# Building the residual rows of `out` inside the time-mix phase: input copy and x2 accumulation moved there, with the x2 scratch tensor removed

A Trainium2 kernel in raw Bass, reviewed for correctness before it was run.

## The reference

~~~python
import numpy as np
import jax
import jax.numpy as jnp
def _softmax(x, axis=-1):
    return jax.nn.softmax(x, axis=axis)
def _gelu(x):
    return jax.nn.gelu(x, approximate=True)
def _silu(x):
    return jax.nn.silu(x)
def _sigmoid(x):
    return jax.nn.sigmoid(x)
def _layernorm(x, axis=-1, eps=1e-05):
    m = jnp.mean(x, axis=axis, keepdims=True)
    v = jnp.var(x, axis=axis, keepdims=True)
    return (x - m) / jnp.sqrt(v + eps)
def _scatter_add(tgt, idx, src, axis=0):
    return tgt.at[idx].add(src)
def _segment_sum(src, seg, n):
    return jax.ops.segment_sum(src, seg, n)
kernel_name = 'mk_prb_d1_jaxref_r4_c1c510'
def setup_inputs(seed: int=0):
    np.random.seed(seed)
    _w = jnp.asarray
    def _L0_attn_setup():
        import jax, jax.numpy as jnp
        import numpy as np
        EPS = 1e-12
        def _ln(x, g, b):
            m = x.mean(-1, keepdims=True)
            v = x.var(-1, keepdims=True)
            return (x - m) / jnp.sqrt(v + EPS) * g + b
        def _shift(x):
            return jnp.pad(x[:, :-1], ((0, 0), (1, 0), (0, 0)))
        key = jax.random.key(seed)
        ks = jax.random.split(key, 20)
        B, T, H = (4, 512, 512)
        I = 4 * H
        f32 = jnp.float32
        def gamma(k):
            return 1.0 + 0.1 * jax.random.normal(k, (H,), f32)
        def beta(k):
            return 0.1 * jax.random.normal(k, (H,), f32)
        def w(k, i, o):
            return 0.02 * jax.random.normal(k, (i, o), f32)
        return {'x': jax.random.normal(ks[0], (B, T, H), f32), 'ln1_g': gamma(ks[1]), 'ln1_b': beta(ks[2]), 'ln2_g': gamma(ks[3]), 'ln2_b': beta(ks[4]), 'tm_g': gamma(ks[5]), 'tm_b': beta(ks[6]), 'time_decay': -(0.2 + jax.random.uniform(ks[7], (H,), f32)), 'time_first': jax.random.uniform(ks[8], (H,), f32), 'Wk': w(ks[9], H, H), 'Wv': w(ks[10], H, H), 'Wr': w(ks[11], H, H), 'Wo': w(ks[12], H, H), 'bo': jnp.zeros((H,), f32), 'cm_g': gamma(ks[13]), 'cm_b': beta(ks[14]), 'Wck': w(ks[15], H, I), 'Wcv': w(ks[16], I, H), 'Wcr': w(ks[17], H, H)}
    _L0_attn_in = _L0_attn_setup()
    def _L0_ffn_setup():
        import jax, jax.numpy as jnp
        import numpy as np
        B, S, HID = (2, 512, 512)
        NUM_HEADS = 16
        HEAD_DIM = HID // NUM_HEADS
        NUM_EXPERTS = 8
        TOP_K = 2
        INTER = 1024
        EPS = 1e-05
        def _rmsnorm(x, w, eps=EPS):
            return x * jax.lax.rsqrt(jnp.mean(x * x, axis=-1, keepdims=True) + eps) * w
        def _moe(x_flat, Wr, Wg, Wu, Wd):
            T = x_flat.shape[0]
            logits = x_flat @ Wr.T
            top_logits, top_idx = jax.lax.top_k(logits, TOP_K)
            probs = jax.nn.softmax(top_logits, axis=-1)
            cw = jnp.zeros((T, NUM_EXPERTS), x_flat.dtype)
            cw = cw.at[jnp.arange(T)[:, None], top_idx].add(probs)
            hg = jnp.einsum('eih,th->eti', Wg, x_flat)
            hu = jnp.einsum('eih,th->eti', Wu, x_flat)
            y = jnp.einsum('ehi,eti->eth', Wd, jax.nn.silu(hg) * hu)
            return jnp.einsum('eth,te->th', y, cw)
        key = jax.random.key(seed)
        ks = jax.random.split(key, 12)
        sd_h = 1.0 / np.sqrt(HID)
        sd_i = 1.0 / np.sqrt(INTER)
        return {'x': jax.random.normal(ks[0], (B, S, HID), jnp.float32), 'Wq': jax.random.normal(ks[1], (HID, HID), jnp.float32) * sd_h, 'Wk': jax.random.normal(ks[2], (HID, HID), jnp.float32) * sd_h, 'Wv': jax.random.normal(ks[3], (HID, HID), jnp.float32) * sd_h, 'Wo': jax.random.normal(ks[4], (HID, HID), jnp.float32) * sd_h, 'w_ln1': jnp.ones((HID,), jnp.float32), 'w_ln2': jnp.ones((HID,), jnp.float32), 'Wr': jax.random.normal(ks[5], (NUM_EXPERTS, HID), jnp.float32) * sd_h, 'Wg': jax.random.normal(ks[6], (NUM_EXPERTS, INTER, HID), jnp.float32) * sd_h, 'Wu': jax.random.normal(ks[7], (NUM_EXPERTS, INTER, HID), jnp.float32) * sd_h, 'Wd': jax.random.normal(ks[8], (NUM_EXPERTS, HID, INTER), jnp.float32) * sd_i}
    _L0_ffn_in = _L0_ffn_setup()
    _d = {'L0_attn_x': _L0_attn_in['x'], 'L0_attn_ln1_g': _L0_attn_in['ln1_g'], 'L0_attn_ln1_b': _L0_attn_in['ln1_b'], 'L0_attn_ln2_g': _L0_attn_in['ln2_g'], 'L0_attn_ln2_b': _L0_attn_in['ln2_b'], 'L0_attn_tm_g': _L0_attn_in['tm_g'], 'L0_attn_tm_b': _L0_attn_in['tm_b'], 'L0_attn_time_decay': _L0_attn_in['time_decay'], 'L0_attn_time_first': _L0_attn_in['time_first'], 'L0_attn_Wk': _L0_attn_in['Wk'], 'L0_attn_Wv': _L0_attn_in['Wv'], 'L0_attn_Wr': _L0_attn_in['Wr'], 'L0_attn_Wo': _L0_attn_in['Wo'], 'L0_attn_bo': _L0_attn_in['bo'], 'L0_attn_cm_g': _L0_attn_in['cm_g'], 'L0_attn_cm_b': _L0_attn_in['cm_b'], 'L0_attn_Wck': _L0_attn_in['Wck'], 'L0_attn_Wcv': _L0_attn_in['Wcv'], 'L0_attn_Wcr': _L0_attn_in['Wcr'], 'L0_ffn_Wq': _L0_ffn_in['Wq'], 'L0_ffn_Wk': _L0_ffn_in['Wk'], 'L0_ffn_Wv': _L0_ffn_in['Wv'], 'L0_ffn_Wo': _L0_ffn_in['Wo'], 'L0_ffn_w_ln1': _L0_ffn_in['w_ln1'], 'L0_ffn_w_ln2': _L0_ffn_in['w_ln2'], 'L0_ffn_Wr': _L0_ffn_in['Wr'], 'L0_ffn_Wg': _L0_ffn_in['Wg'], 'L0_ffn_Wu': _L0_ffn_in['Wu'], 'L0_ffn_Wd': _L0_ffn_in['Wd']}
    _x0 = _d['L0_attn_x']
    _d['L0_attn_x'] = jax.random.normal(jax.random.fold_in(jax.random.key(seed), 1), (4, 512, 512), dtype=_x0.dtype)
    del _x0
    return _d
def reference(L0_attn_x, L0_attn_ln1_g, L0_attn_ln1_b, L0_attn_ln2_g, L0_attn_ln2_b, L0_attn_tm_g, L0_attn_tm_b, L0_attn_time_decay, L0_attn_time_first, L0_attn_Wk, L0_attn_Wv, L0_attn_Wr, L0_attn_Wo, L0_attn_bo, L0_attn_cm_g, L0_attn_cm_b, L0_attn_Wck, L0_attn_Wcv, L0_attn_Wcr, L0_ffn_Wq, L0_ffn_Wk, L0_ffn_Wv, L0_ffn_Wo, L0_ffn_w_ln1, L0_ffn_w_ln2, L0_ffn_Wr, L0_ffn_Wg, L0_ffn_Wu, L0_ffn_Wd):
    def _L0_attn_ref(x, ln1_g, ln1_b, ln2_g, ln2_b, tm_g, tm_b, time_decay, time_first, Wk, Wv, Wr, Wo, bo, cm_g, cm_b, Wck, Wcv, Wcr):
        import jax, jax.numpy as jnp
        import numpy as np
        EPS = 1e-12
        def _ln(x, g, b):
            m = x.mean(-1, keepdims=True)
            v = x.var(-1, keepdims=True)
            return (x - m) / jnp.sqrt(v + EPS) * g + b
        def _shift(x):
            return jnp.pad(x[:, :-1], ((0, 0), (1, 0), (0, 0)))
        B, T, H = x.shape
        x1 = _ln(x, ln1_g, ln1_b)
        xln = _ln(x1, tm_g, tm_b)
        xs = _shift(xln)
        mix = xln * time_first + xs * (1.0 - time_first)
        v = xln @ Wv
        r = jax.nn.sigmoid(mix @ Wr)
        dec = jnp.exp(time_decay[None, :] * (T - 1 - jnp.arange(T))[:, None])
        vmix = jnp.einsum('bth,th->bh', v, dec)[:, None, :]
        time_out = r * (vmix @ Wo + bo)
        x2 = x + time_out
        xc = _ln(_ln(x2, ln2_g, ln2_b), cm_g, cm_b)
        xcs = _shift(xc)
        kc = jnp.square(jax.nn.relu(xcs @ Wck))
        vc = kc @ Wcv
        rc = jax.nn.sigmoid(xc @ Wcr)
        return x2 + rc * vc
    def _L0_ffn_ref(x, Wq, Wk, Wv, Wo, w_ln1, w_ln2, Wr, Wg, Wu, Wd):
        import jax, jax.numpy as jnp
        import numpy as np
        B, S, HID = (2, 512, 512)
        NUM_HEADS = 16
        HEAD_DIM = HID // NUM_HEADS
        NUM_EXPERTS = 8
        TOP_K = 2
        INTER = 1024
        EPS = 1e-05
        def _rmsnorm(x, w, eps=EPS):
            return x * jax.lax.rsqrt(jnp.mean(x * x, axis=-1, keepdims=True) + eps) * w
        def _moe(x_flat, Wr, Wg, Wu, Wd):
            T = x_flat.shape[0]
            logits = x_flat @ Wr.T
            top_logits, top_idx = jax.lax.top_k(logits, TOP_K)
            probs = jax.nn.softmax(top_logits, axis=-1)
            cw = jnp.zeros((T, NUM_EXPERTS), x_flat.dtype)
            cw = cw.at[jnp.arange(T)[:, None], top_idx].add(probs)
            hg = jnp.einsum('eih,th->eti', Wg, x_flat)
            hu = jnp.einsum('eih,th->eti', Wu, x_flat)
            y = jnp.einsum('ehi,eti->eth', Wd, jax.nn.silu(hg) * hu)
            return jnp.einsum('eth,te->th', y, cw)
        b, s, hid = x.shape
        residual = x
        xn = _rmsnorm(x, w_ln1)
        q = (xn @ Wq.T).reshape(b, s, NUM_HEADS, HEAD_DIM)
        k = (xn @ Wk.T).reshape(b, s, NUM_HEADS, HEAD_DIM)
        v = (xn @ Wv.T).reshape(b, s, NUM_HEADS, HEAD_DIM)
        scale = 1.0 / np.sqrt(HEAD_DIM)
        attn = jnp.einsum('bqhd,bkhd->bhqk', q, k) * scale
        causal = jnp.tril(jnp.ones((s, s), bool))
        attn = jnp.where(causal[None, None], attn, -jnp.inf)
        attn = jax.nn.softmax(attn, axis=-1)
        h = jnp.einsum('bhqk,bkhd->bqhd', attn, v).reshape(b, s, hid)
        x = residual + h @ Wo.T
        residual = x
        xn = _rmsnorm(x, w_ln2)
        moe_out = _moe(xn.reshape(-1, hid), Wr, Wg, Wu, Wd).reshape(b, s, hid)
        return residual + moe_out
    x = L0_attn_x
    xn = _layernorm(x, axis=-1)
    x = x + _L0_attn_ref(xn, L0_attn_ln1_g, L0_attn_ln1_b, L0_attn_ln2_g, L0_attn_ln2_b, L0_attn_tm_g, L0_attn_tm_b, L0_attn_time_decay, L0_attn_time_first, L0_attn_Wk, L0_attn_Wv, L0_attn_Wr, L0_attn_Wo, L0_attn_bo, L0_attn_cm_g, L0_attn_cm_b, L0_attn_Wck, L0_attn_Wcv, L0_attn_Wcr) + _L0_ffn_ref(xn, L0_ffn_Wq, L0_ffn_Wk, L0_ffn_Wv, L0_ffn_Wo, L0_ffn_w_ln1, L0_ffn_w_ln2, L0_ffn_Wr, L0_ffn_Wg, L0_ffn_Wu, L0_ffn_Wd)
    return x
_drawn_inputs = setup_inputs
def setup_inputs(seed=0):
    import zlib
    import numpy as np
    out = dict(_drawn_inputs(seed))
    spreads = {'L0_attn_bo': (0.0, 0.494), 'L0_ffn_w_ln1': (1.0, 0.6), 'L0_ffn_w_ln2': (1.0, 0.6)}
    factors = {'L0_attn_ln1_g': 8.0,
     'L0_attn_ln1_b': 6.775,
     'L0_attn_ln2_g': 8.0,
     'L0_attn_ln2_b': 8.0,
     'L0_attn_tm_g': 8.0,
     'L0_attn_tm_b': 5.715,
     'L0_attn_time_decay': 4.97,
     'L0_attn_time_first': 8.0,
     'L0_attn_Wr': 6.826,
     'L0_attn_cm_g': 8.0,
     'L0_attn_cm_b': 8.0,
     'L0_attn_Wcr': 6.846}
    for name, (base, spread) in spreads.items():
        noise = np.random.default_rng([zlib.crc32(name.encode()), seed]).standard_normal(out[name].shape)
        drawn = base * np.exp(spread * noise) if base else spread * noise
        out[name] = jnp.asarray(drawn.astype(out[name].dtype))
    for name, factor in factors.items():
        out[name] = (out[name] * factor).astype(out[name].dtype)
    return out
~~~

## The kernel before

This version passed the check below.

Parts that the change does not touch are left out, as marked.

~~~python
from contextlib import ExitStack
import concourse.bass as bass
from concourse import mybir
F32 = mybir.dt.float32
F32R = mybir.dt.float32r
BF16 = mybir.dt.bfloat16
ALU = mybir.AluOpType
ACT = mybir.ActivationFunctionType
AX = mybir.AxisListType
P = 128
B, S, H = 4, 512, 512
TT = S // P
HC = H // P
HEADS, HD = 16, 32
E = 8
I_CM = 2048
I_MOE = 1024
CH = 256
CK = CH // P
CHUNKS_E = I_MOE // CH
T_ALL = B * TT
TILE = 256
TP = TILE // P
UNITS = (2 * B * S - E) // P + E
WIDES = 16
NARROWS = UNITS - TP * WIDES
TILES = WIDES + NARROWS
TURN_SUBS = 2 * TP + 1
MAX_UNITS = B * S // P
ROUTE = 2 * TT * E + 2 * TT
TOKENS = B * S
SUBS = (NARROWS + 1) * TURN_SUBS
I32 = mybir.dt.int32
NEG = -1.0e30
LN_EPS = 1e-5
LN12_EPS = 1e-12
RMS_EPS = 1e-5
QK_SCALE = HD ** -0.5
# ... lines 39 to 44 left out
def time_mix_phase(nc, psum, ident, d):
    MOMENTS, AFFINE = 2 * TT + 2, 2 * TT
    FIRST = MOMENTS + 1
    STATS_A = FIRST + AFFINE + MOMENTS
    STATS_C = 2 * MOMENTS + AFFINE
    signals = []
    with ExitStack() as ctx:
        def sb(name, shape, dt=F32):
            return ctx.enter_context(nc.sbuf_tensor("tm_" + name, shape, dt))
        def sem(name):
            signals.append(nc.alloc_semaphore(name="tm_" + name))
            return signals[-1]
        with ExitStack() as shared:
            w_stage = shared.enter_context(nc.sbuf_tensor("tm_w_stage", [P, 3, HC * H], F32))
# ... lines 59 to 73 left out
        x_in = sb("x_in", [P, TT, H])
        xn = sb("xn", [P, TT, H])
        t1 = sb("t1", [P, TT, H])
        xT = sb("xT", [P, HC, S + 2])
# ... lines 78 to 81 left out
        m_lo = sb("m_lo", [P, HC, S], F32R)
        x2 = sb("x2", [P, TT, H])
        xc_hi = sb("xc_hi", [P, HC, S], F32R)
        xc_lo = sb("xc_lo", [P, HC, S], F32R)
        vmix = sb("vmix", [P, HC])
        A, A_TWICE, C = range(3)
# ... lines 88 to 112 left out
        v_done = sem("v_done")
        vmix_step = sem("vmix_step")
        r_done = sem("r_done")
        r_ready = sem("r_ready")
        res_loaded = sem("res_loaded")
        x2_step = sem("x2_step")
        xc_hi_ready = sem("xc_hi_ready")
        xc_lo_ready = sem("xc_lo_ready")
        rc_done = sem("rc_done")
        rc_ready = sem("rc_ready")
        xn_out = sem("xn_out")
        x2_out = sem("x2_out")
        xc_out = sem("xc_out")
        rc_out = sem("rc_out")
        N_CONST = 6
        CONSTS = HC + 4
        R = TT + 1
        tokens = "(j p) h -> p j h"
        block = ctx.enter_context(nc.Block())
        @block.sync
        def _(sp):
            def load_x(b):
                sp.dma_start(x_in[:, :, :], d["x"][b].rearrange(tokens, p=P)).then_inc(x_loaded, 16)
            def xn_rows_out(b):
                sp.wait_ge(xn_ready, b * TT + TT)
                sp.dma_start(d["xn"][b].rearrange(tokens, p=P), xn[:, :, :]).then_inc(xn_out, 16)
            def xc_halves_out(b):
                sp.wait_ge(xc_hi_ready, b * HC + HC)
                sp.dma_start(d["xc_hi"][b], xc_hi[:, :, :].bitcast(F32)).then_inc(xc_out, 16)
                sp.wait_ge(xc_lo_ready, b * HC + HC)
                sp.dma_start(d["xc_lo"][b], xc_lo[:, :, :].bitcast(F32)).then_inc(xc_out, 16)
            def sequence(b, before, more, more2):
                sp.wait_ge(xn_out, b * 16 + 16)
                sp.dma_start(xn_res[:, :, :], d["xn"][b].rearrange(tokens, p=P)).then_inc(res_loaded, 16)
                if more:
                    xn_rows_out(b + 1)
                if more2:
                    sp.wait_ge(stat[A], (b + 1) * STATS_A + FIRST + TT)
                    load_x(b + 2)
                sp.wait_ge(x2_step, b * 2 * TT + 2 * TT)
                sp.dma_start(d["x2"][b].rearrange(tokens, p=P), x2[:, :, :]).then_inc(x2_out, 16)
                if before:
                    xc_halves_out(b - 1)
            load_x(0)
            sp.dma_start(vecs[:, :, :], d["vecs"]).then_inc(const_in, 16)
            for n in range(4):
                sp.dma_start(rows[:, n, :], d["rows"][n:n + 1, :].partition_broadcast(P)).then_inc(const_in, 16)
            sp.dma_start(bo_row[:, :], d["rows"][4:5, :]).then_inc(const_in, 16)
            for n in range(3):
                sp.dma_start(w_stage[:, n, :], d["w_tm"][n]).then_inc(w_in, 16)
            sp.dma_start(wo[:, :, :], d["w_tm"][3].rearrange("p (k n) -> p k n", k=HC)).then_inc(res_loaded, 16)
            xn_rows_out(0)
            sp.wait_ge(stat[A], FIRST + TT)
            load_x(1)
            sp.wait_ge(res_loaded, 16)
            sp.wait_ge(consts_ready, CONSTS)
            sp.wait_ge(w_lo_ready, 3)
            sequence(0, False, True, True)
            with sp.Fori(1, B - 2) as b:
                sequence(b, True, True, True)
            sequence(B - 2, True, True, False)
            sequence(B - 1, True, False, False)
            xc_halves_out(B - 1)
            sp.wait_ge(w_in, 16 * 3)
            sp.wait_ge(xn_out, 16 * B)
            sp.wait_ge(x2_out, 16 * B)
            sp.wait_ge(xc_out, 32 * (B + 1))
            sp.wait_ge(rc_out, 16 * (B + TT))
        @block.gpsimd
        def _(pool):
            pool.iota(steps_left[:, :], [[-1, S]], base=S - 1, channel_multiplier=0,
                      allow_small_or_imprecise_dtypes=True).then_inc(steps_ready, 1)
            pool.memset(minus_half[:, :, :], -0.5).then_inc(steps_ready, 1)
            pool.wait_ge(steps_ready, 2)
            def inverse_root(chain, at):
                pool.wait_ge(stat[chain], at + 2 * TT + 1)
                pool.tensor_tensor(rstd[:, chain, :], var_eps[:, chain, :], minus_half[:, 0, :],
                                   ALU.pow).then_inc(rstd_ready[chain], 1)
            def inverse_roots_x(b):
                pool.wait_ge(stat[A], b * STATS_A + 2 * TT + 2)
                pool.tensor_tensor(rstd[:, A:C, :], var_eps[:, A:C, :], minus_half[:, :, :],
                                   ALU.pow).then_inc(rstd_ready[A], 1)
            def low(dst, src, hi, hi_ready, first, step, ready):
                for c in range(HC):
                    pool.wait_ge(hi_ready, first + step * (c + 1))
                    pool.tensor_tensor(dst[:, c, :], src(c), hi[:, c, :].bitcast(F32), ALU.subtract).then_inc(ready, 1)
            def low_x(b):
                low(x_lo, lambda c: xT[:, c, 1:S + 1], x_hi, x_split, b * 3 * HC, 3, x_lo_ready)
            def low_mix(b):
                low(m_lo, lambda c: mix[:, c, :], m_hi, m_hi_ready, b * HC, 1, m_lo_ready)
            def low_xc(b, xcT):
                low(xc_lo, lambda c: xcT[:, c, :], xc_hi, xc_hi_ready, b * HC, 1, xc_lo_ready)
            def sequence(b, before, more):
                if before:
                    inverse_root(C, (b - 1) * STATS_C)
                if more:
                    inverse_roots_x(b + 1)
                if before:
                    inverse_root(C, (b - 1) * STATS_C + MOMENTS + AFFINE)
                if more:
                    inverse_root(A, (b + 1) * STATS_A + FIRST + AFFINE)
                if before:
                    low_xc(b - 1, xcT)
                if more:
                    low_x(b + 1)
                    low_mix(b + 1)
            inverse_roots_x(0)
            inverse_root(A, FIRST + AFFINE)
            low_x(0)
            low_mix(0)
            sequence(0, False, True)
            with pool.Fori(1, B - 1) as b:
                sequence(b, True, True)
            sequence(B - 1, True, False)
            inverse_root(C, (B - 1) * STATS_C)
            inverse_root(C, (B - 1) * STATS_C + MOMENTS + AFFINE)
            low_xc(B - 1, mix)
        @block.scalar
        def _(act):
            def normed(dst, src, chain, end, ready):
                act.wait_ge(stat[chain], end)
                for j in range(TT):
                    act.activation(dst[:, j, :], src[:, j, :], ACT.Identity, bias=nmr[:, chain, j:j + 1],
                                   scale=rstd[:, chain, j:j + 1]).then_inc(ready, 1)
            def norm_x(b):
                normed(xn, x_in, A, b * STATS_A + FIRST, xn_ready)
            def norm_x1(b):
                normed(t1, t1, A, (b + 1) * STATS_A, norm_ready[A])
            def norm_x2(b):
                normed(t2, t2, C, (b + 1) * STATS_C, norm_ready[C])
# ... lines 243 to 263 left out
            def gate_r(b, before):
                if before:
                    act.wait_ge(x2_out, b * 16)
                for j in range(TT):
                    act.wait_ge(r_done, b * R + j + 1)
                    act.activation(x2[:, j, :], psum[HC + j][:, :], ACT.Sigmoid).then_inc(r_ready, 1)
            def gate_rc(b, rc, last=False):
                for j in range(TT):
                    act.wait_ge(rc_done, b * TT + j + 1)
                    act.activation(rc[:, j, :], psum[HC + j][:, :], ACT.Sigmoid).then_inc(rc_ready, 1)
                    if last:
                        act.wait_ge(rc_ready, b * TT + TT + j + 1)
                        act.dma_start(d["rc"][b][j * P:(j + 1) * P, :], rc[:, j, :]).then_inc(rc_out, 16)
                if not last:
                    act.wait_ge(rc_ready, b * TT + 2 * TT)
                    act.dma_start(d["rc"][b].rearrange(tokens, p=P), rc[:, :, :]).then_inc(rc_out, 16)
            def sequence(b, before, more):
                if more:
# ... lines 282 to 315 left out
        def _(dve):
# ... lines 317 to 354 left out
            def first_moments_x2(b):
                moments(C, x2, b * STATS_C, LN12_EPS)
            def norm_x2(b):
                at = b * STATS_C
                scales(C, at + MOMENTS, b * 2)
                affine_norm(C, t2, x2, R_G2, R_B2, at + MOMENTS, C)
                moments(C, t2, at + MOMENTS + AFFINE, LN12_EPS)
            def mixed(b):
# ... lines 363 to 378 left out
            def residual(b):
                dve.wait_ge(r_done, b * R + R)
                for j in range(TT):
                    dve.wait_ge(r_ready, b * TT + j + 1)
                    dve.tensor_tensor(x2[:, j, :], x2[:, j, :], psum[0][:, :], ALU.mult).then_inc(x2_step, 1)
                dve.wait_ge(res_loaded, b * 16 + 32)
                for j in range(TT):
                    dve.wait_ge(x2_step, b * 2 * TT + j + 1)
                    dve.tensor_tensor(x2[:, j, :], x2[:, j, :], xn_res[:, j, :], ALU.add).then_inc(x2_step, 1)
                dve.wait_ge(x2_step, b * 2 * TT + 2 * TT)
            def sequence(b, before, more, more2):
                if more:
# ... lines 391 to 437 left out
        def _(pe):
# ... lines 439 to 470 left out
            def time_row(b):
# ... lines 472 to 474 left out
                pe.matmul(psum[0][:, :], lhsT=ones_row[:, :], rhs=bo_row[:, :], start=False,
                          stop=True).then_inc(r_done, 1)
            def rc(b):
                pe.wait_ge(xc_lo_ready, b * HC + HC)
                by_token(2, xc_hi, xc_lo, rc_done)
            def sequence(b, before, more):
# ... lines 481 to 488 left out
                if more:
                    pe.wait_ge(x2_step, b * 2 * TT + TT)
                    turn_x(b + 1)
                if before:
# ... lines 493 to 509 left out
class Router:
    MEMBER, SLOTS, DONE = 1, 38 + E, 50 + E
    MASKS, CONSTS = 5, 10
    def __init__(self, nc, ctx, routing):
        def sb(nm, shape, dt=F32):
            return ctx.enter_context(nc.sbuf_tensor("rt_" + nm, shape, dt))
# ... lines 516 to 563 left out
    def use(self, ctx, rank_bank, total_bank, raw):
        def sem(nm):
            return ctx.enter_context(self.nc.semaphore("rt_" + nm))
# ... lines 567 to 715 left out
def heads_phase(nc, psum, ident, causal, routing, first_tile, route, d):
    N = B * HEADS
    LAG = 5
    SLOTS = 8
    SET = 4
    PAIRS = HEADS // 2
    PAIR = 2 * HD
    V_SLOTS = 3
    O_SLOTS = 6
    RAW = 6
    STACK = 3 * HD
    DEEP = 4
    CHUNKS = I_CM // (DEEP * P)
    STEPS = N + LAG + 2
    FIRST_PROJ = HEADS + LAG + 1
    V_HI_COLS, V_HI_STEP, V_HI_TILE = 7 * HD, 4 * HD, 3 * HD
    V_LO_COLS, V_LO_STEP, V_LO_TILE = 3 * HD, 2 * HD, HD
    S_PARTS = (((3, 0),), ((2, 0), (0, 3 * P)), ((1, 0),))
    T_PARTS = (((0, 0),), ((3, 0), (1, P)), ((2, 0),))
    T_COLS = (512, 512, 256)
    T_AT = {0: 0, 3: S, 1: S + P, 2: 2 * S}
    PT_COLS = sum(T_COLS)
# ... lines 738 to 750 left out
    def step_of(k):
# ... lines 752 to 754 left out
        return STEPS
    order, fresh, slices = [], [], []
    def lay_out():
        placed = 0
        for m in range(DEEP):
            slices.append(("up", 0, 0, m))
        for n in range(B * CHUNKS):
            b, c = divmod(n, CHUNKS)
            downs = [("down", b, c, m) for m in range(DEEP)]
            block = []
            for m in range(DEEP):
                block.append(("up", b, c, m))
                here = len(order) + len(block)
                if m < DEEP - 1 and placed < B and step_of(here) >= HEADS * placed + FIRST_PROJ:
                    cut = m + 1
                    for i in range(cut):
                        mine = [("proj", placed, 0, q) for q in range(DEEP) if q * cut // DEEP == i]
                        fresh.append([len(slices) + q for q in range(len(mine))])
                        slices.extend(mine)
                    for i in range(DEEP):
                        block.append(("proj", placed, 0, i))
                        fresh.append([])
                    rest = DEEP - cut
# ... lines 778 to 786 left out
            for m in range(DEEP):
                block.append(downs[m])
                if n + 1 < B * CHUNKS:
                    fresh.append([len(slices)])
                    slices.append(("up", *divmod(n + 1, CHUNKS), m))
                else:
                    fresh.append([])
            order.extend(block)
        assert placed == B and len(fresh) == len(order) == B * 2 * DEEP * CHUNKS + B * TT
    lay_out()
    PIECES = len(order)
    ups_before = [sum(o[0] == "up" for o in order[:k]) for k in range(PIECES + 1)]
    sums_before = [k - ups_before[k] for k in range(PIECES + 1)]
    adds_before = [B + sum(o[0] == "proj" or o[0] == "down" and o[2] == CHUNKS - 1 for o in order[:k])
                   for k in range(PIECES + 1)]
    slice_at = {w: n for n, w in enumerate(slices)}
    proj_at = [order.index(("proj", b, 0, 0)) for b in range(B)]
    assert proj_at[B - 1] == pieces_before(STEPS)
    square_at, scale_at, turn_at, logits_at = {}, {}, {}, {}
    choose_at, odds_at, weigh_at = {}, {}, {}
    for b in range(B):
        k0 = proj_at[b]
        slow = 2 if b < B - 1 else 1
        for j in range(TT):
            square_at[k0 + 1 + j] = b, j
            scale_at[k0 + 2 + slow * j] = b, j
# ... lines 813 to 819 left out
    TAIL = proj_at[B - 1]
# ... lines 821 to 824 left out
    with ExitStack() as ctx:
        def sb(name, shape, dt=F32):
            return ctx.enter_context(nc.sbuf_tensor("hd_" + name, shape, dt))
        def sem(name):
            return ctx.enter_context(nc.semaphore("hd_" + name))
# ... lines 830 to 834 left out
        with ExitStack() as same:
            p_full, o, relu, a = (same.enter_context(nc.sbuf_tensor("hd_" + n, shape, F32)) for n, shape in (
# ... lines 837 to 912 left out
        xn_in = sem("xn_in")
        sq_ready = sem("sq_ready")
        mean_ready = sem("mean_ready")
        rstd_ready = sem("rstd_ready")
        norm_ready = sem("norm_ready")
        rows_out = [sem(f"rows_out{n}") for n in range(2)]
        rows_turned = sem("rows_turned")
        xT_ready = sem("xT_ready")
        logits_done = sem("logits_done")
        logits_taken = sem("logits_taken")
        routed = sem("routed")
        odds_ready = sem("odds_ready")
        x_out = sem("x_out")
        added = sem("added")
        table_filled = sem("table_filled")
        table_in = sem("table_in")
        sent = sem("sent")
        first_in = sem("first_in")
        first_rows = sem("first_rows")
        CONSTS = 6
        S_BANK, T_BANK = psum[0:2], psum[2:4]
        o_bank, misc_bank = psum[4], psum[7]
        def up_bank(k):
            return psum[4] if k >= TAIL and ups_before[k] % 2 else psum[5]
        def sum_bank(k):
            return psum[0] if k >= TAIL and sums_before[k] % 2 else psum[6]
        tokens = "(j p) h -> p j h"
        x_cols = slice(2, S + 2)
        def pieces(s):
# ... lines 942 to 944 left out
        def _(sp):
            def load_slice(w):
                kind, b, c, m = slices[w]
                src = {"up": d["w_up"][c * DEEP + m], "down": d["w_dn"][c * DEEP + m],
                       "proj": d["w_o"][m]}[kind]
                sp.dma_start(raw[:, w % RAW, :], src).then_inc(raw_in[w % RAW], 16)
            def load_slot(g):
# ... lines 952 to 960 left out
            def load_xn(b):
                sp.dma_start(xp[:, :, :], d["xn"][b].rearrange(tokens, p=P)).then_inc(xn_in, 16)
            def load_gate(b, j):
                n = b * TT + j
                sp.dma_start(gate[:, n % 2, :], d["rc"][b, j * P:(j + 1) * P, :]).then_inc(gate_in[n % 2], 16)
            load_slice(0)
            load_slot(0)
# ... lines 968 to 975 left out
                sp.wait_ge(w_lo_ready, w + 1)
                load_slice(w + RAW)
                load_slot(w + 2)
            sp.dma_start(vecs[:, :, :], d["vecs"]).then_inc(const_in, 16)
            sp.dma_start(wr[:, :, :], d["w_r"]).then_inc(const_in, 16)
            for g in range(DEEP + 2, SLOTS):
                load_slot(g)
            load_v(0)
            load_v(1)
            load_xn(0)
            for j in range(2):
                load_gate(0, j)
            for b in range(B):
                sp.dma_start(d["out"][b * S:(b + 1) * S, :].rearrange("(p r) h -> p (r h)", p=P),
                             d["x"][b].rearrange("(p r) h -> p (r h)", p=P)).then_inc(x_out, 16)
            def follow(k):
                for w in fresh[k]:
                    if w + RAW < len(slices):
                        sp.wait_ge(w_lo_ready, w + 1)
                        load_slice(w + RAW)
                kind, b, c, m = order[k]
                if kind == "up" and c == CHUNKS - 1 and m == DEEP - 1 and b + 1 < B:
                    sp.wait_ge(up_done, ups_before[k] + 1)
                    load_mix(b + 1)
                if kind == "down" and c == CHUNKS - 1 and b * TT + m + 2 < B * TT:
                    sp.wait_ge(gated, b * TT + m + 1)
                    load_gate(*divmod(b * TT + m + 2, TT))
            for s in range(STEPS):
# ... lines 1004 to 1011 left out
                if s % HEADS == 0 and 2 * HEADS <= s:
                    b = s // HEADS - 1
                    sp.wait_ge(norm_ready, b * TT)
                    sp.wait_ge(added, 16 * adds_before[proj_at[b - 1] + TT])
                    load_xn(b)
            for k in range(TAIL, PIECES):
                follow(k)
                if k == proj_at[B - 1] + TT:
                    sp.wait_ge(turned_done, 3 * N)
                    sp.dma_start(first_tile[2][:, :, :], d["vecs"]).then_inc(first_in, 16)
            sp.wait_ge(sent, B * 32 * TT)
            sp.dma_start(routing[0][:, :, :], d["table"].rearrange("(p s) w -> p s w", p=P)).then_inc(table_in, 16)
            sp.wait_ge(route.step, route.DONE)
            e = sp.value_load(routing[1][0:1, 0:1], min_val=0, max_val=E - 1)
            sp.dma_start(first_tile[1][:, :], d["w_moe"][e * CHUNKS_E]).then_inc(first_in, 16)
            sp.wait_ge(first_in, 16 * 2)
            sp.wait_ge(first_rows, 16 * TP)
            sp.wait_ge(x_out, 16 * B)
            for n in range(2):
                sp.wait_ge(rows_out[n], 16 * B * TT // 2)
        @block.gpsimd
        def _(pool):
            pool.memset(v_hi[:, :, :, :].bitcast(F32), 0.0).then_inc(consts_ready, 1)
            pool.memset(v_lo[:, :, :, :].bitcast(F32), 0.0).then_inc(consts_ready, 1)
            pool.wait_ge(consts_ready, 2)
            for place in range(2):
                at = 2 * HD + place * V_HI_STEP
                pool.memset(v_hi[:, :, :, at:at + HD].bitcast(F32), 1.0).then_inc(consts_ready, 1)
            pool.iota(prefer[:, :], [[-1, E]], base=E, channel_multiplier=0,
                      allow_small_or_imprecise_dtypes=True).then_inc(consts_ready, 1)
            pool.memset(minus_half[:, :], -0.5).then_inc(consts_ready, 1)
            pool.wait_ge(consts_ready, CONSTS)
            pool.wait_ge(x_out, 16 * B)
            for b in range(B):
                pool.dma_start(d["out"][b * S:(b + 1) * S, :].rearrange("(p r) h -> p (r h)", p=P),
                               d["x2"][b].rearrange("(p r) h -> p r h", p=P), accum_op=ALU.add, max_dma_last_dim=4 * H).then_inc(added, 16)
            def add_rows(k, b, j, src):
                pool.wait_ge(added, 16 * adds_before[k])
                at = b * S + j * P
                pool.dma_start(d["out"][at:at + P, :], src[:, j, :], accum_op=ALU.add, max_dma_last_dim=4 * H).then_inc(added, 16)
            def cut(i, part):
                pool.wait_ge(exp_ready, 3 * i + part + 1)
                at = (0, S, 2 * S)[part]
                blocks = len(T_PARTS[part])
                pool.affine_select(out=p_full[:, i % 2, at:at + blocks * P], in_=p_full[:, i % 2, at:at + blocks * P],
                                   compare_op=ALU.is_ge, fill=0.0, base=0, pattern=[[0, blocks], [1, P]],
                                   channel_multiplier=-1).then_inc(cut_ready, 1)
            def inverse_root(k):
                if k in square_at:
                    b, j = square_at[k]
                    pool.wait_ge(mean_ready, b * TT + j + 1)
                    pool.tensor_tensor(rstd[:, j:j + 1], mean_sq[:, j:j + 1], minus_half[:, :], ALU.pow).then_inc(rstd_ready, 1)
            def add(k):
                kind, b, c, j = order[k]
                if kind == "proj":
                    pool.wait_ge(sum_taken, sums_before[k] + 1)
                    add_rows(k, b, j, xp)
                if kind == "down" and c == CHUNKS - 1:
                    pool.wait_ge(gated, b * TT + j + 1)
                    add_rows(k, b, j, acc)
# ... lines 1072 to 1089 left out
            for k in range(TAIL, PIECES):
# ... lines 1091 to 1099 left out
                if k == count_at + 2:
                    pool.wait_ge(table_filled, 16)
                    pool.wait_ge(route.step, route.SLOTS)
                    for b in range(B):
                        for t in range(TT):
                            for n in range(2):
                                pool.indirect_dma_start(
                                    out=d["table"],
                                    out_offset=bass.IndirectOffsetOnAxis(ap=route.places[:, n, b, t:t + 1], axis=0),
                                    in_=route.pair[:, n, b, t, :], in_offset=None).then_inc(sent, 16)
            pool.wait_ge(table_in, 16)
            for j in range(TP):
                pool.indirect_dma_start(
                    out=first_tile[0][:, j, :], out_offset=None, in_=d["rows_in"].rearrange("b s h -> (b s) h"),
                    in_offset=bass.IndirectOffsetOnAxis(ap=routing[0][:, j, 0:1], axis=0),
                    bounds_check=TOKENS - 1, oob_is_err=False).then_inc(first_rows, 16)
            pool.wait_ge(added, 16 * adds_before[PIECES])
        @block.scalar
        def _(act):
            def weight(w):
                kind, b, c, m = slices[w]
                act.wait_ge(raw_in[w % RAW], w // RAW * 16 + 16)
                if kind == "up":
                    n = (b * CHUNKS + c) * DEEP + m - DEEP
                    if n >= 0:
                        act.wait_ge(up_done, n + 1)
                    dst = up_hi[:, m, :, :].rearrange("p k n -> p (k n)")
                else:
                    k = order.index((kind, b, c, 0))
                    if sums_before[k]:
                        act.wait_ge(sum_done, sums_before[k])
                    dst = down_hi[:, m, :]
                act.activation(dst, raw[:, w % RAW, :], ACT.Copy).then_inc(w_hi_ready, 1)
            def begin(k):
                kind, b, c, m = order[k]
                if kind == "up":
                    n = ups_before[k]
# ... lines 1137 to 1151 left out
            def finish(k):
                kind, b, c, m = order[k]
                if kind == "up":
                    n = ups_before[k]
                    act.wait_ge(a_full, n + 1)
                    act.activation(a_hi[:, m, :], a[:, m, :], ACT.Copy).then_inc(a_hi_ready, 1)
                if k in square_at:
                    b, j = square_at[k]
                    act.wait_ge(sum_taken, sums_before[proj_at[b]] + j + 1)
                    if b or j:
                        act.wait_ge(sq_ready, b * TT + j)
                    act.activation(junk[:, :], xp[:, j, :], ACT.Square,
                                   accum_out=sq[:, j:j + 1]).then_inc(sq_ready, 1)
                if k in scale_at:
# ... lines 1166 to 1173 left out
                    act.wait_ge(norm_ready, n + 1)
                    act.dma_start(d["rows_in"][b, j * P:(j + 1) * P, :], rows[:, j % 2, :]).then_inc(rows_out[n % 2], 16)
                if k in odds_at:
                    b = odds_at[k]
# ... lines 1178 to 1253 left out
        def _(dve):
# ... lines 1255 to 1262 left out
            def begin(k):
# ... lines 1264 to 1272 left out
                if kind == "down" and c == 0:
                    if b:
                        dve.wait_ge(added, 16 * adds_before[order.index(("down", b - 1, CHUNKS - 1, m)) + 1])
                    dve.tensor_copy(acc[:, m, :], sum_bank(k)[:, :]).then_inc(sum_taken, 1)
                elif kind == "down":
# ... lines 1278 to 1422 left out
        def _(pe):
# ... lines 1424 to 1486 left out
            def total(k, left_hi, left_lo, j, ready):
# ... lines 1488 to 1498 left out
                last.then_inc(sum_done, 1)
            def down(k, b, c, j):
                def ready(q):
                    pe.wait_ge(w_lo_ready, slice_at["down", b, c, q] + 1)
                    pe.wait_ge(a_lo_ready, ups_before[k] - DEEP + q + 1)
                total(k, lambda q: a_hi[:, q, :], lambda q: a_lo[:, q, :], j, ready)
            def project(k, b, j):
                def ready(q):
                    pe.wait_ge(w_lo_ready, slice_at["proj", b, 0, q] + 1)
                    pe.wait_ge(o_lo_ready, b * HC + q + 1)
                total(k, lambda q: o_hi[:, (b * HC + q) % O_SLOTS, :], lambda q: o_lo[:, (b * HC + q) % O_SLOTS, :], j, ready)
# ... lines 1510 to 1576 left out
def experts_phase(nc, psum, ident, routing, first_tile, d):
    C = CHUNKS_E
    WU, WD = HC * CH, 2 * HC * CH
    WW = WD + CK * H
    TURNS = NARROWS
    WIDE_A, WIDE_B, NARROW = range(3)
    PER_TURN = 3 * C
    LAST = TILES * C - TURNS * PER_TURN
    JS = (TP, TP, 1)
    SUB_AT = (0, TP, 2 * TP)
    ADDED = 16 * TURN_SUBS
    ADDED_FIRST = ADDED
    TAKEN = 3
    table, experts = routing
    first_x, first_w, gain = first_tile
    with ExitStack() as ctx:
        def sb(nm, shape, dt=F32):
            return ctx.enter_context(nc.sbuf_tensor("ex_" + nm, shape, dt))
        def sem(nm):
            return ctx.enter_context(nc.semaphore("ex_" + nm))
# ... lines 1597 to 1639 left out
        UP_PARTS = (slice(0, WU), slice(WU, WD))
        DOWN = slice(WD, WW)
# ... lines 1642 to 1680 left out
        def _(pool):
# ... lines 1682 to 1686 left out
            def fetch(pos, turn, count):
                at = slice(SUB_AT[pos], SUB_AT[pos] + JS[pos])
                pool.tensor_copy(fetch_at[:, at, :],
                                 table[:, bass.ds(turn * TURN_SUBS + SUB_AT[pos], JS[pos]), :]).then_inc(fetch_at_ready, 1)
                pool.wait_ge(fetch_at_ready, count)
                pool.tensor_tensor(idle[:, 1:2], idle[:, 0:1], idle[:, 0:1], ALU.add)
# ... lines 1693 to 1708 left out
            def take_places(chunk):
                pos = chunk.pos
                at = slice(SUB_AT[pos], SUB_AT[pos] + JS[pos])
                pool.tensor_copy(add_at[:, at, :],
                                 table[:, bass.ds(chunk.turn * TURN_SUBS + SUB_AT[pos], JS[pos]), :]).then_inc(add_at_ready, 1)
            def step(chunk, more):
                ahead = chunk.next(2)
# ... lines 1716 to 1911 left out
        def _(pe):
# ... lines 1913 to 1955 left out
            def turn_a(chunk):
# ... lines 1957 to 1965 left out
                i.then_inc(a_turned, 1)
            def down(chunk):
                pe.wait_ge(wd_lo_ready, chunk.g + 1)
                if chunk.narrow:
# ... lines 1970 to 2004 left out
def project_phase(nc, psum, ident, d):
    N_W = 3
    with ExitStack() as ctx:
        def sb(name, shape, dt=F32):
            return ctx.enter_context(nc.sbuf_tensor("pj_" + name, shape, dt))
        def sem(name):
            return ctx.enter_context(nc.semaphore("pj_" + name))
# ... lines 2012 to 2054 left out
        def _(sp):
            def load_x(b):
                sp.dma_start(xn[:, :, :], d["xn"][b].rearrange(tokens, p=P)).then_inc(xn_loaded, 16)
            def features_out(src, which, groups, b, out):
                for part in range(HC):
# ... lines 2060 to 2090 left out
        def _(act):
            def squares(b):
                act.wait_ge(xn_loaded, b * 16 + 16)
                for j in range(TT):
                    act.activation(junk[:, j, :], xn[:, j, :], ACT.Square, accum_out=sq[:, j:j + 1]).then_inc(sq_ready, 1)
            def scaled(b):
                act.wait_ge(rstd_ready, b + 1)
                for j in range(TT):
                    act.activation(xn[:, j, :], xn[:, j, :], ACT.Copy, scale=rstd[:, j:j + 1]).then_inc(norm_ready, 1)
            def high_w(n):
                act.wait_ge(w_in[n], 16)
# ... lines 2102 to 2174 left out
        def _(pe):
            def turn(b):
                pe.wait_ge(norm_ready, b * TT + TT)
                for c in range(HC):
                    if b:
                        pe.wait_ge(q_lo_ready, (b - 1) * HC + c + 1)
                    for j in range(TT):
                        i = pe.transpose(psum[HC + c][:, j * P:(j + 1) * P], xn[:, j, c * P:(c + 1) * P], ident)
                    i.then_inc(x_turned, 1)
            def by_feature(n, b, bank, done):
# ... lines 2185 to 2214 left out
def constants(nc, ident, causal, d):
    with ExitStack() as ctx:
        filled = ctx.enter_context(nc.semaphore("c_filled"))
        block = ctx.enter_context(nc.Block())
        @block.gpsimd
        def _(pool):
            pool.memset(ident[:, :], 0.0).then_inc(filled, 1)
            pool.memset(causal[:, :], 0.0).then_inc(filled, 1)
            pool.wait_ge(filled, 2)
            pool.affine_select(out=ident[:, :], in_=ident[:, :], compare_op=ALU.not_equal, fill=1.0, base=0,
                               pattern=[[-1, P]], channel_multiplier=1).then_inc(filled, 1)
            pool.affine_select(out=causal[:, S - P:S], in_=causal[:, S - P:S], compare_op=ALU.is_ge, fill=NEG, base=0,
                               pattern=[[-1, P]], channel_multiplier=1).then_inc(filled, 1)
            pool.wait_ge(filled, 4)
def build(nc, d):
    for name, shape in (("xn", [B, S, H]), ("x2", [B, S, H]), ("rc", [B, S, H]), ("rows_in", [B, S, H]),
                        ("xc_hi", [B, P, HC, S]), ("xc_lo", [B, P, HC, S]),
                        ("qk", [B, HC, 3 * HD, HC, 2, S]), ("v", [B, P, TT, H])):
        d[name] = nc.dram_tensor("scratch_" + name, shape, F32, kind="Internal").ap()
    d["table"] = nc.dram_tensor("scratch_table", [P * SUBS, 2], I32, kind="Internal").ap()
    with ExitStack() as ctx:
        psum = [ctx.enter_context(nc.psum_tensor(f"bank{n}", [P, 512], F32)) for n in range(8)]
        ident = ctx.enter_context(nc.sbuf_tensor("ident", [P, P], F32))
        causal = ctx.enter_context(nc.sbuf_tensor("causal", [P, S], BF16))
        routing = (ctx.enter_context(nc.sbuf_tensor("table", [P, SUBS, 2], I32)),
                   ctx.enter_context(nc.sbuf_tensor("experts", [P, TILES], I32)))
        def first_tensors(scope, name):
            return (scope.enter_context(nc.sbuf_tensor(name + "_x", [P, TP, H], F32)),
                    scope.enter_context(nc.sbuf_tensor(name + "_w", [P, 2 * HC * CH + CK * H], F32)),
                    scope.enter_context(nc.sbuf_tensor(name + "_gain", [P, 8, HC], F32)))
# ... lines 2245 to 2253 left out
def kernel(**inputs):
# ... lines 2255 to 2258 left out
    def in_tiles(w):
        k = w.shape[0] // P
        return w.reshape(k, P, -1).transpose(1, 0, 2).reshape(P, -1)
    def up_chunks(w):
# ... lines 2263 to 2286 left out
    d = {n[3:]: nc.dram_tensor(n, a.shape, F32, kind="ExternalInput").ap() for n, a in arrays.items()}
    d["out"] = nc.dram_tensor("out", [TOKENS + TILE, H], F32, kind="ExternalOutput").ap()
# ... lines 2289 to 2292 left out
~~~

## The change

The time-mix phase used to store x2 to a DRAM scratch tensor, and the heads phase later copied x into `out` and accumulated the scratch onto it. Now the sync engine copies each batch of x into `out` during the time-mix sequence. The Pool queue then accumulates x2 onto those rows straight from SBUF. This saves a DRAM round trip of x2 and clears the four copies and four accumulates from the start of the heads phase. The counts of `added` lose their offset of B accordingly.

~~~diff
--- before.py
+++ after.py
@@ -121,8 +121,9 @@
         rc_done = sem("rc_done")
         rc_ready = sem("rc_ready")
         xn_out = sem("xn_out")
         x2_out = sem("x2_out")
+        x_copied = sem("x_copied")
         xc_out = sem("xc_out")
         rc_out = sem("rc_out")
         N_CONST = 6
         CONSTS = HC + 4
@@ -148,10 +149,11 @@
                     xn_rows_out(b + 1)
                 if more2:
                     sp.wait_ge(stat[A], (b + 1) * STATS_A + FIRST + TT)
                     load_x(b + 2)
+                sp.dma_start(d["out"][bass.ds(b * S, S), :].rearrange("(p r) h -> p (r h)", p=P),
+                             d["x"][b].rearrange("(p r) h -> p (r h)", p=P)).then_inc(x_copied, 16)
                 sp.wait_ge(x2_step, b * 2 * TT + 2 * TT)
-                sp.dma_start(d["x2"][b].rearrange(tokens, p=P), x2[:, :, :]).then_inc(x2_out, 16)
                 if before:
                     xc_halves_out(b - 1)
             load_x(0)
             sp.dma_start(vecs[:, :, :], d["vecs"]).then_inc(const_in, 16)
@@ -174,9 +176,9 @@
             sequence(B - 1, True, False, False)
             xc_halves_out(B - 1)
             sp.wait_ge(w_in, 16 * 3)
             sp.wait_ge(xn_out, 16 * B)
-            sp.wait_ge(x2_out, 16 * B)
+            sp.wait_ge(x_copied, 16 * B)
             sp.wait_ge(xc_out, 32 * (B + 1))
             sp.wait_ge(rc_out, 16 * (B + TT))
         @block.gpsimd
         def _(pool):
@@ -201,10 +203,16 @@
             def low_mix(b):
                 low(m_lo, lambda c: mix[:, c, :], m_hi, m_hi_ready, b * HC, 1, m_lo_ready)
             def low_xc(b, xcT):
                 low(xc_lo, lambda c: xcT[:, c, :], xc_hi, xc_hi_ready, b * HC, 1, xc_lo_ready)
+            def add_x2(b):
+                pool.wait_ge(x_copied, b * 16 + 16)
+                pool.wait_ge(x2_step, b * 2 * TT + 2 * TT)
+                pool.dma_start(d["out"][bass.ds(b * S, S), :].rearrange(tokens, p=P), x2[:, :, :], accum_op=ALU.add,
+                               max_dma_last_dim=4 * H).then_inc(x2_out, 16)
             def sequence(b, before, more):
                 if before:
+                    add_x2(b - 1)
                     inverse_root(C, (b - 1) * STATS_C)
                 if more:
                     inverse_roots_x(b + 1)
                 if before:
@@ -223,11 +231,13 @@
             sequence(0, False, True)
             with pool.Fori(1, B - 1) as b:
                 sequence(b, True, True)
             sequence(B - 1, True, False)
+            add_x2(B - 1)
             inverse_root(C, (B - 1) * STATS_C)
             inverse_root(C, (B - 1) * STATS_C + MOMENTS + AFFINE)
             low_xc(B - 1, mix)
+            pool.wait_ge(x2_out, 16 * B)
         @block.scalar
         def _(act):
             def normed(dst, src, chain, end, ready):
                 act.wait_ge(stat[chain], end)
@@ -796,9 +806,9 @@
     lay_out()
     PIECES = len(order)
     ups_before = [sum(o[0] == "up" for o in order[:k]) for k in range(PIECES + 1)]
     sums_before = [k - ups_before[k] for k in range(PIECES + 1)]
-    adds_before = [B + sum(o[0] == "proj" or o[0] == "down" and o[2] == CHUNKS - 1 for o in order[:k])
+    adds_before = [sum(o[0] == "proj" or o[0] == "down" and o[2] == CHUNKS - 1 for o in order[:k])
                    for k in range(PIECES + 1)]
     slice_at = {w: n for n, w in enumerate(slices)}
     proj_at = [order.index(("proj", b, 0, 0)) for b in range(B)]
     assert proj_at[B - 1] == pieces_before(STEPS)
@@ -921,9 +931,8 @@
         logits_done = sem("logits_done")
         logits_taken = sem("logits_taken")
         routed = sem("routed")
         odds_ready = sem("odds_ready")
-        x_out = sem("x_out")
         added = sem("added")
         table_filled = sem("table_filled")
         table_in = sem("table_in")
         sent = sem("sent")
@@ -984,11 +993,8 @@
             load_v(1)
             load_xn(0)
             for j in range(2):
                 load_gate(0, j)
-            for b in range(B):
-                sp.dma_start(d["out"][b * S:(b + 1) * S, :].rearrange("(p r) h -> p (r h)", p=P),
-                             d["x"][b].rearrange("(p r) h -> p (r h)", p=P)).then_inc(x_out, 16)
             def follow(k):
                 for w in fresh[k]:
                     if w + RAW < len(slices):
                         sp.wait_ge(w_lo_ready, w + 1)
@@ -1025,9 +1031,8 @@
             e = sp.value_load(routing[1][0:1, 0:1], min_val=0, max_val=E - 1)
             sp.dma_start(first_tile[1][:, :], d["w_moe"][e * CHUNKS_E]).then_inc(first_in, 16)
             sp.wait_ge(first_in, 16 * 2)
             sp.wait_ge(first_rows, 16 * TP)
-            sp.wait_ge(x_out, 16 * B)
             for n in range(2):
                 sp.wait_ge(rows_out[n], 16 * B * TT // 2)
         @block.gpsimd
         def _(pool):
@@ -1040,14 +1045,11 @@
             pool.iota(prefer[:, :], [[-1, E]], base=E, channel_multiplier=0,
                       allow_small_or_imprecise_dtypes=True).then_inc(consts_ready, 1)
             pool.memset(minus_half[:, :], -0.5).then_inc(consts_ready, 1)
             pool.wait_ge(consts_ready, CONSTS)
-            pool.wait_ge(x_out, 16 * B)
-            for b in range(B):
-                pool.dma_start(d["out"][b * S:(b + 1) * S, :].rearrange("(p r) h -> p (r h)", p=P),
-                               d["x2"][b].rearrange("(p r) h -> p r h", p=P), accum_op=ALU.add, max_dma_last_dim=4 * H).then_inc(added, 16)
             def add_rows(k, b, j, src):
-                pool.wait_ge(added, 16 * adds_before[k])
+                if adds_before[k]:
+                    pool.wait_ge(added, 16 * adds_before[k])
                 at = b * S + j * P
                 pool.dma_start(d["out"][at:at + P, :], src[:, j, :], accum_op=ALU.add, max_dma_last_dim=4 * H).then_inc(added, 16)
             def cut(i, part):
                 pool.wait_ge(exp_ready, 3 * i + part + 1)
@@ -2226,9 +2228,9 @@
             pool.affine_select(out=causal[:, S - P:S], in_=causal[:, S - P:S], compare_op=ALU.is_ge, fill=NEG, base=0,
                                pattern=[[-1, P]], channel_multiplier=1).then_inc(filled, 1)
             pool.wait_ge(filled, 4)
 def build(nc, d):
-    for name, shape in (("xn", [B, S, H]), ("x2", [B, S, H]), ("rc", [B, S, H]), ("rows_in", [B, S, H]),
+    for name, shape in (("xn", [B, S, H]), ("rc", [B, S, H]), ("rows_in", [B, S, H]),
                         ("xc_hi", [B, P, HC, S]), ("xc_lo", [B, P, HC, S]),
                         ("qk", [B, HC, 3 * HD, HC, 2, S]), ("v", [B, P, TT, H])):
         d[name] = nc.dram_tensor("scratch_" + name, shape, F32, kind="Internal").ap()
     d["table"] = nc.dram_tensor("scratch_table", [P * SUBS, 2], I32, kind="Internal").ap()
~~~

## The check

The check is the build for the chip, then a run in the instruction-level simulator with its race detector on. The run must end, and the outputs must be finite and agree with the reference within bounds. The ways it can end:

A. it passes
B. a data race: two accesses to the same memory (SBUF, PSUM or DRAM) that nothing orders, a PSUM bank conflict among them
C. a semaphore race: a wait that different increments can meet, or an increment or clear that is not ordered with a wait and can change what the wait sees
D. deadlock or hang: instructions wait on each other for ever, whether the build finds the cycle, the simulator stops, or the run times out
E. NaN or inf turns up in an output or on the way
F. wrong values: finite, but they differ from the reference by more than the check allows
G. a read of memory that was never written or still holds another tile's data, or an access out of bounds
H. the build refuses the kernel: no space, an operand or instruction that the hardware rules do not allow, or a check of the builder such as low-precision accumulation
I. the chip stops the program with an error

## The review, before the run

**Life of `x2` in SBUF: safe.** ACT writes it in `gate_r`, and DVE finishes it in `residual`, up to `x2_step` = b*8+8. `add_x2` waits for exactly that count before its DMA reads the buffer. The next overwrite waits `act.wait_ge(x2_out, b * 16)`. The DMA of batch b is issued only after `gate_r(b)` passed that wait, so increments of `x2_out` from two batches are never open together.

**Deadlock: none found.** `add_x2(b-1)` opens Pool's `sequence(b)`, just before `inverse_root(C, ...)`, which needs finished x2 anyway. The copy of batch b-1 sits behind `xn_rows_out(b)` and, under `more2`, `stat[A]` of batch b. Both are fed by `inverse_roots_x(b)`, which Pool issued in `sequence(b-1)`. ACT's order is partly hidden. A cycle would need `norm_x(b+1)` to come after `norm_x2(b)`, which does not fit the pipeline.

**`out` in DRAM.** The x copy must land before the accumulate, because an accumulate reads its destination and writes it later. The only order is `pool.wait_ge(x_copied, b * 16 + 16)`. Across phases, `pool.wait_ge(x2_out, 16 * B)` and the block's end order these adds before `add_rows`.

**`x_copied`: the place that deserves the least trust.** One semaphore carries four SP copies, and Pool waits at the values 16, 32, 48 and 64. Each intermediate wait is sound only if the next copy is issued after that wait passed or after the earlier copy landed. SP itself never waits on `x_copied` until the end.

- Copy 1 against the wait for 16: SP first runs `xn_rows_out(2)`. That needs `norm_x(2)`, hence `inverse_roots_x(2)`, which Pool issues in `sequence(1)` after `add_x2(0)`. Ordered.
- Copy 2 against the wait for 32: the same chain through `xn_rows_out(3)` and Pool's `sequence(2)`. Ordered.
- Copy 3 against the wait for 48: SP runs `sequence(B - 1, True, False, False)`, so `xn_rows_out` and the `stat[A]` wait both drop out. After issuing copy 2, SP waits `x2_step` ≥ 24, then `xc_hi_ready` and `xc_lo_ready` ≥ 2*HC, which come no later than Pool's `sequence(2)`. It then waits `xn_out` ≥ 64, from a DMA issued before copy 2, and issues copy 3. None of these implies that copy 2 landed or that Pool passed `add_x2(2)` in its `sequence(3)`.

So copies 2 and 3 can be in flight together. The wait for 48 can be met by copies 0, 1 and 3, or by a mix of engine increments from 2 and 3. The accumulate of batch 2 may then start on rows that copy 2 still writes.

A common queue does not help. The Trainium skill, "DMA: Bandwidth & Descriptors", says completion is not FIFO per issuing engine. It also says that two DMAs in flight on one semaphore can satisfy an intermediate wait early.

The older code respects this: `raw_in[w % RAW]`, `gate_in[n % 2]`, `rows_out[n % 2]`, and `sp.wait_ge(res_loaded, 16)` before the next DMA on that semaphore. The removed `x_out` was waited on only at its total of 16*B.

A repair is `sp.wait_ge(x_copied, b * 16)` before each copy, or alternating semaphores.

**Counts.** `x_copied` gets 4*16 and SP's final wait is 64. `x2_out` gets 64 and Pool's final wait is 64. `adds_before` loses B together with the four removed increments. `add_rows` skips its wait at zero. These balance.

**Shapes and bounds.** The `tokens` view gives [P, TT, H] on both sides. `bass.ds(b * S, S)` stays within 2048 rows, and `(b - 1) * S` is at least 0 from `Fori(1, B - 1)`. A register-held offset on an accumulating Pool DMA is the one form not visible elsewhere, which leaves a small build risk.

**Numerics.** x + x2 in fp32, in the same order as before. No uninitialised rows are added.

Chances: A 0.20, B 0.07, C 0.62, D 0.04, E 0.01, F 0.01, G 0.01, H 0.03, I 0.01.

Forecast: C.

## The result

The version failed with a semaphore race.

~~~text
SemaphoreRace: Pool (I-301) waits for semaphore $134 tm_x_copied >= 48, which can be met by SP (I-126) (incremented it to 48) and also by SP (I-134) (incremented it to 64): on hardware the wait may pass after either.
~~~

## The repair

A later version passed the same check. Against the failing version:

~~~diff
--- before.py
+++ after.py
@@ -144,18 +144,20 @@
                 sp.dma_start(d["xc_lo"][b], xc_lo[:, :, :].bitcast(F32)).then_inc(xc_out, 16)
             def sequence(b, before, more, more2):
                 sp.wait_ge(xn_out, b * 16 + 16)
                 sp.dma_start(xn_res[:, :, :], d["xn"][b].rearrange(tokens, p=P)).then_inc(res_loaded, 16)
                 if more:
                     xn_rows_out(b + 1)
                 if more2:
                     sp.wait_ge(stat[A], (b + 1) * STATS_A + FIRST + TT)
                     load_x(b + 2)
+                if before:
+                    sp.wait_ge(x_copied, b * 16)
                 sp.dma_start(d["out"][bass.ds(b * S, S), :].rearrange("(p r) h -> p (r h)", p=P),
                              d["x"][b].rearrange("(p r) h -> p (r h)", p=P)).then_inc(x_copied, 16)
                 sp.wait_ge(x2_step, b * 2 * TT + 2 * TT)
                 if before:
                     xc_halves_out(b - 1)
             load_x(0)
             sp.dma_start(vecs[:, :, :], d["vecs"]).then_inc(const_in, 16)
             for n in range(4):
                 sp.dma_start(rows[:, n, :], d["rows"][n:n + 1, :].partition_broadcast(P)).then_inc(const_in, 16)
~~~

## Why

**The fault.** One semaphore, `x_copied`, counts four DMA copies, and Pool waits at values between them. Nothing holds back the last copy until the one before it has landed or Pool has passed its wait.

The increment is in SP's `sequence(b, ...)`, where each copy ends with `.then_inc(x_copied, 16)`. Copies b = 0, 1, 2, 3 bring the count to 16, 32, 48 and 64. The wait is in `add_x2`: `pool.wait_ge(x_copied, b * 16 + 16)`. The value 48 therefore belongs to b = 2. Pool runs `add_x2(2)` at the head of `sequence(B - 1, True, False)`. The tool's increment to 48 is the copy of batch 2, and its increment to 64 is the copy of batch 3.

**Why 16 and 32 are ordered.**
- Before copy 1, SP runs `xn_rows_out(2)`. That needs `xn_ready`, which needs `inverse_roots_x(2)`, and Pool issues it in `sequence(1)` after `add_x2(0)`. Copy 1 therefore follows the wait for 16.
- Before copy 2, `xn_rows_out(3)` depends in the same way on `inverse_roots_x(3)` in Pool's `sequence(2)`, after `add_x2(1)`. Copy 2 follows the wait for 32.

**Why 48 is not.** SP's last call is `sequence(B - 1, True, False, False)`, so `xn_rows_out` and the `stat[A]` wait drop out. Between copies 2 and 3 SP waits for three things:
- `x2_step` >= 24, which DVE reaches in batch 2 without `add_x2(2)`.
- `xc_hi_ready` and `xc_lo_ready` >= 2*HC. The second comes from `low_xc(1, ...)` in Pool's `sequence(2)`.
- `xn_out` >= 64, from a DMA issued before copy 2.

None of these follows Pool's wait for 48 or the landing of copy 2. Both copies can be in flight, and either one's increments can carry the count to 48. The wait for 64 is safe because 64 is the total.

**The repair.** It is one statement before the copy:

`if before:`
`sp.wait_ge(x_copied, b * 16)`

`before` is true for b = 1, 2 and 3. SP now issues copy b only when all b earlier copies have landed, so at most one copy is in flight. Copy 3 starts only at 48, and a wait for 48 can be met only by copy 2.

This cures the fault. The wait for 48 now means that batch 2's rows of `out` hold x, which is what the accumulate needs. It adds no cycle, because a copy waits on nothing once issued. For b = 1 and 2 the order already existed, so there the wait is a second guard that keeps the sequence uniform. The repair diff contains nothing else, so every other line of the original change stood in a version that passed: the moved accumulate, the `bass.ds` offset, the new `adds_before` and the removed scratch.

**Not settled.** The tool printed one race. Whether wrong values would have appeared in the simulator is not shown. What the added wait costs in time is not shown either.

## On a chip

It could do harm: the skill page on DMA says that two DMAs in flight on one semaphore can satisfy an intermediate wait before the first has landed, and that a write falling inside an accumulate's read and write of the same bytes is lost. Batch 2's accumulate into `out` could then lose x2, or add onto rows not yet filled. The code puts several waits between the two copies, so the overlap may be rare; no chip run is shown.

## The review in hindsight

The review was right, down to the value 48 and the pair of copies. The deciding step was to trace what SP waits for before each copy separately, instead of trusting the steady state of the loop. It saw that with `sequence(B - 1, True, False, False)` "`xn_rows_out` and the `stat[A]` wait both drop out", and then checked each remaining wait between copies 2 and 3 for a link to Pool's wait.

Its first proposed repair, `sp.wait_ge(x_copied, b * 16)` before each copy, is the one later used, under `if before`. The build risk it kept open, a register-held offset on an accumulating Pool DMA, did not materialise: the repaired version keeps that form and passed.

## What to carry to other kernels

When several DMAs share one semaphore and another engine waits at an intermediate value, show for each value that the next DMA's increments cannot help to meet that wait before the earlier DMA has landed, for example because the next DMA is issued only after that wait has passed or after the earlier DMA has landed. Issue order on one queue does not show it, since DMA completion is not FIFO per issuing engine. Check the peeled last calls of a pipelined loop by themselves: a flag that turns off work can also turn off the only wait that ordered the semaphore. In this kernel, a wait by the issuer for the earlier copies' full count before the next copy gave the missing order.
